# A change to a kernel

A Trainium2 kernel in Tile for eight cores. Each change is traced through the code before it is run; then its result is given, and at the end why.

## The inputs

From the reference program:

~~~python
kernel_name = 'mk_adj_ffn_d1_adj_256_b664ec'
~~~

The reference program's inputs, by name, type and shape, before any split over the cores:

~~~text
x: bfloat16 [3327, 256]
adj: bfloat16 [3327, 3327]
L0_gnn_W: bfloat16 [256, 256]
L0_gnn_We: bfloat16 [8, 1]
L0_gnn_be: bfloat16 [8]
L0_gnn_a_src: bfloat16 [8, 32]
L0_gnn_a_dst: bfloat16 [8, 32]
L0_gnn_Wr: bfloat16 [256, 256]
L0_gnn_br: bfloat16 [256]
L0_ffn_ln1_w: bfloat16 [256]
L0_ffn_ln2_w: bfloat16 [256]
L0_ffn_wq: bfloat16 [256, 256]
L0_ffn_wk: bfloat16 [128, 256]
L0_ffn_wv: bfloat16 [128, 256]
L0_ffn_wo: bfloat16 [256, 256]
L0_ffn_router_w: bfloat16 [8, 256]
L0_ffn_w1: bfloat16 [8, 682, 256]
L0_ffn_w2: bfloat16 [8, 256, 682]
L0_ffn_w3: bfloat16 [8, 682, 256]
~~~

## The kernel

This version passes the check below. Parts that the changes do not touch are left out, as marked.

~~~python
import ml_dtypes
import numpy as np
from concourse import mybir, bass
import concourse.tile as tile
F32, F16, BF16 = mybir.dt.float32, mybir.dt.float16, mybir.dt.bfloat16
U16, U32 = mybir.dt.uint16, mybir.dt.uint32
ALU = mybir.AluOpType
ACT = mybir.ActivationFunctionType
AX = mybir.AxisListType
N, NPAD, M, P, T, C = 3327, 3328, 416, 104, 4, 256
KS = 6
K1 = KS + 1
NV = 24
HID = 682
NKT = 26
# ... lines 16 to 44 left out
def kernel(tc, ins, outs):
# ... lines 46 to 50 left out
    V, S, G, PE, SY = nc.vector, nc.scalar, nc.gpsimd, nc.tensor, nc.sync
# ... lines 52 to 73 left out
    from contextlib import ExitStack
    with ExitStack() as st:
# ... lines 76 to 85 left out
        S.dma_start(out=wn[:], in_=ins["L0_gnn_W"][:, :].rearrange("(a p) c -> p a c", p=128))
        cp = ct("cp", [128, 128 + 128 + 2 * NV + 16 + CAP], F32)
        S.dma_start(out=cp[:], in_=cpack_d[:, :])
# ... lines 89 to 93 left out
        S.dma_start(out=asd[:, 0, :], in_=ins["L0_gnn_a_dst"][:, :].flatten().rearrange("(a p) -> p a", p=128))
        S.dma_start(out=asd[:, 1, :], in_=ins["L0_gnn_a_src"][:, :].flatten().rearrange("(a p) -> p a", p=128))
        iot = ct("iot", [P, CAP], F16)
        G.tensor_copy(iot[:], cp[0:P, 272 + 2 * NV:])
        idh = ct("idh", [128, 128], F16)
        G.tensor_copy(idh[:], ident)
        ltrb = ct("ltrb", [P, P], BF16)
        G.tensor_copy(ltrb[:], cp[0:P, 128:128 + P])
# ... lines 102 to 110 left out
        tiny = ct("tiny", [128, 1], F32)
        V.memset(tiny[:], 1e-20)
# ... lines 113 to 115 left out
        G.memset(ones_m[:], 1.0)
        zrow = ct("zrow", [1, 512], BF16)
        G.memset(zrow[:], 0.0)
# ... lines 119 to 121 left out
        G.memset(flg[:], 0.0)
        foff_t = ct("foff", [128, 20], F32)
        G.memset(foff_t[:], 0.0)
        G.memset(foff_t[:, 8:12], -float(NV))
        G.memset(foff_t[:, 12:16], -69.0)
        G.memset(foff_t[:, 16:17], 1.0 - CAP)
# ... lines 128 to 138 left out
        wqT = ct("wqT", [128, 2, 256], BF16)
        wqR = ct("wqR", [128, 2, 256], BF16)
        wkT = ct("wkT", [128, 2, 128], BF16)
        wkR = ct("wkR", [128, 2, 128], BF16)
# ... lines 143 to 145 left out
        vaug = ct("vaug", [128, NKT, 2, 192], F16)
        kall = ct("kall", [65, 2, NKT, 8, 16], F16)
        ko = ct("ko", [64, 2, M], F16)
        qa = ct("qa", [65, 4, M], F16)
# ... lines 150 to 153 left out
        def rsqrt_act(dst, src, eps, tmp):
            S.activation(tmp, src, ACT.Ln, bias=eps)
            S.activation(dst, tmp, ACT.Exp, scale=-0.5)
        def route(t, yT, pl_, pp_):
# ... lines 158 to 160 left out
            V.tensor_tensor(x2[:, t, :], ps[:], y[:, t, :], ALU.add)
# ... lines 162 to 166 left out
            V.scalar_tensor_tensor(sc[:, 0:1], m2[:, 0:1], m2[:, 0:1], m2[:, 1:2], ALU.mult, ALU.add)
# ... lines 168 to 170 left out
            S.copy(fl16[:, t, :], fl[:])
# ... lines 172 to 188 left out
            S.activation(ex[:], lg[:], ACT.Exp, bias=sm[:, 0:1], accum_out=sm[:, 1:2])
            ez = pl_.tile([P, 8], F32, name="ez")
            V.scalar_tensor_tensor(ez[:], lg[:], t8[:, 1:2], ex[:], ALU.is_ge, ALU.mult, accum_out=sm[:, 2:3])
            V.scalar_tensor_tensor(sm[:, 3:4], sm[:, 1:2], 1e-9, sm[:, 2:3], ALU.mult, ALU.add)
# ... lines 193 to 198 left out
        with ExitStack() as sa:
            pa = sa.enter_context(tc.tile_pool(name="pa", bufs=1))
            pk = sa.enter_context(tc.tile_pool(name="pk", bufs=2))
            pp = sa.enter_context(tc.tile_pool(name="ppA", bufs=1, space=bass.MemoryType.PSUM))
            adv = adj[0:3320, :].rearrange("(m r) c -> r m c", r=8)
            adt = [pa.tile([128, NPAD], BF16, name="adt%d" % t, tag="adt", bufs=3) for t in range(T)]
            for t in range(T):
                V.memset(adt[t][0:P, N:NPAD], 0.0)
            def load_adj(t):
                if t < 3:
                    SY.dma_start(out=adt[t][0:P, 0:N], in_=adv[bass.ds(pid, 1), t * P:(t + 1) * P, :].rearrange("o p c -> (o p) c"))
                else:
                    SY.dma_start(out=adt[t][0:103, 0:N], in_=adv[bass.ds(pid, 1), 312:415, :].rearrange("o p c -> (o p) c"))
                    SY.dma_start(out=adt[t][103:104, 0:N], in_=adj[bass.ds(lastr, 1), :])
            dmask = pa.tile([P, 8 * P], BF16, name="dmask")
            SY.dma_start(out=dmask[:], in_=dmask_d[bass.ds(pid, 1), :, :].rearrange("o p j -> (o p) j"))
# ... lines 215 to 239 left out
            G.tensor_copy(lnwf[:], lnw[:])
# ... lines 241 to 254 left out
            rope = ct("rope", [128, 2, M], F32)
            SY.dma_start(out=rope[:], in_=rope_d[bass.ds(pid, 1), :, :, :].rearrange("o p a m -> (o p) a m"))
            maskb = ct("maskb", [128, 16], BF16)
            SY.dma_start(out=maskb[:], in_=mask_d[bass.ds(pid, 1), :, :].rearrange("o p a -> (o p) a"))
            lal = ct("lal", [128, M], F32)
            SY.dma_start(out=lal[:], in_=lal_d[bass.ds(pid, 1), :].to_broadcast([128, M]))
            SY.dma_start(out=kall[64:65, :, :, :, :].rearrange("p g k r u -> p (g k r u)"), in_=mone_d[:, :])
            csel = ct("csel", [128, 3, 128], BF16)
            SY.dma_start(out=csel[:], in_=csel_d[:, :, :])
            keys = [pa.tile([P, NPAD], U32, name="key%d" % i) for i in range(2)]
            for i in range(2):
                kv16 = keys[i][:].bitcast(U16).rearrange("p (j two) -> p j two", two=2)
                G.iota(kv16[:, :, 0].rearrange("p (m r) -> p m r", r=8), pattern=[[1, M], [M, 8]], base=0, channel_multiplier=0,
                       allow_small_or_imprecise_dtypes=True)
            def transpose_to(dst_fn, src, nchunk, rows=128):
                for a in range(nchunk):
                    for ck in range(2):
                        ps = pp.tile([128, 128], BF16, name="ptr", tag="ptr", bufs=2)
# ... lines 273 to 277 left out
            def perm_dst(dst):
                def f(ps, ck, a):
                    S.copy(dst[:, ck, :].rearrange("p (d h) -> p h d", h=8)[:, a * 4:(a + 1) * 4, :],
                           ps[:].rearrange("p (h d) -> p h d", d=32))
                return f
            def plain_dst(dst):
                def f(ps, ck, a):
                    S.copy(dst[:, ck, a * 128:(a + 1) * 128], ps[:])
                return f
            def rot_transpose(dst, rot, src, nch):
                for ck in range(2):
                    ps = pp.tile([128, 2, 128], BF16, name="pdup", tag="ptr", bufs=2)
# ... lines 290 to 292 left out
                    S.copy(dst[:, ck, :], flat)
                    pv = flat.rearrange("p (h two d) -> p h two d", two=2, d=32)
                    rv = rot[:, ck, :].rearrange("p (h two d) -> p h two d", two=2, d=32)
                    for hf in range(2):
                        S.copy(rv[:, :, hf, :], pv[:, :, 1 - hf, :])
                    yield
            with tc.high_priority():
                for _ in transpose_to(perm_dst(WT), wn, 2):
# ... lines 301 to 306 left out
                for ck in range(2):
                    ps = pp.tile([128, 16], F32, name="pwsd", tag="ptr", bufs=2)
# ... lines 309 to 315 left out
                G.memset(pay[:, :, 1:3, 12:13], 0.0)
                Gts = [pa.tile([128, 2, K1, 272], U16, name="Gt%d" % i) for i in range(2)]
                for i in range(2):
                    G.memset(Gts[i][96:128, :, KS, :], 0)
                mv = pa.tile([P, T, 2], F32, name="mv")
                rs = pa.tile([P, T], F32, name="rs")
                for t in range(T):
                    bs = pk.tile([P, 6], F32, name="bs")
# ... lines 324 to 327 left out
                for t in range(T):
                    xn = pk.tile([P, C], F32, name="xn")
                    V.tensor_scalar(xn[:], xt[:, t, :], mv[:, t, 0:1], rs[:, t:t + 1], ALU.subtract, ALU.mult)
                    ps = pp.tile([128, 2, P], F32, name="pxn", tag="pxn" if t % 2 == 0 else "pst")
# ... lines 332 to 334 left out
                    S.copy(hi, ps[:])
                    V.tensor_tensor(xnT[:, 1, :, t * P:(t + 1) * P], ps[:], hi, ALU.subtract)
                def xn_matmul(ps, rhs, t, start, stop):
                    for i, (hl, ck) in enumerate(((0, 0), (0, 1), (1, 0), (1, 1))):
                        PE.matmul(ps, lhsT=xnT[:, hl, ck, t * P:(t + 1) * P], rhs=rhs[:, ck, :], start=start and i == 0, stop=stop and i == 3)
                for t in range(T):
                    ph = pp.tile([P, 272], F32, name="ph", tag="ph" if t % 2 == 0 else "pn")
                    xn_matmul(ph[:, 0:256], WT, t, True, True)
                    xn_matmul(ph[:, 256:272], wsd, t, True, True)
                    S.copy(hrow[:, t, 0:256].bitcast(F16), ph[:, 0:256])
                    S.copy(hrow[:, t, 256:272].bitcast(F32), ph[:, 256:264])
                    V.tensor_tensor(pay[:, t, :, 13:21], ph[:, 264:272].unsqueeze(1).to_broadcast([P, 3, 8]),
                                    beb[0:P, :].unsqueeze(1).to_broadcast([P, 3, 8]), ALU.add)
# ... lines 348 to 353 left out
            G.memset(sel[:, :, 1:3, 0:P], 0.0)
            G.memset(sel[:, :, 0, P:128], 0.0)
            G.tensor_copy(sel[:, :, 0, 0:P], ident[0:P, 0:P].unsqueeze(1).to_broadcast([P, T, P]))
            selb = pa.tile([P, T, 3, 128], BF16, name="selb")
            G.tensor_copy(selb[:, :, 0, :], sel[:, :, 0, :])
            G.memset(selb[:, :, 1:3, 0:P], 0.0)
            selTb = pa.tile([128, T, 2, P], BF16, name="selTb")
            NSEG = 8
            SEG = NPAD // NSEG
            B3 = [128, K1, 8]
            selT = pa.tile([128, T, P], F16, name="selT")
            zb = pa.tile([128, T, K1, 8], F32, name="zb")
            nov = pa.tile([P, T, 2], F32, name="nov")
            brp = pa.tile([1, 256], BF16, name="brp")
            xb = pa.tile([P, T, C], F32, name="xb")
            def weights():
                yield from rot_transpose(wkT, wkR, wkn, 1)
                yield from transpose_to(plain_dst(wvT), wvn, 1)
                yield from rot_transpose(wqT, wqR, wqn, 2)
                yield from transpose_to(plain_dst(woT), won, 2)
                for ck in range(2):
                    ps = pp.tile([128, 8], BF16, name="prw", tag="ptr", bufs=2)
                    PE.transpose(ps[:], rwn[:, ck * 128:(ck + 1) * 128], idb[0:8, 0:8])
                    S.copy(rwT[:, ck, :], ps[:])
                    yield
            def residual():
                S.copy(brp[:].rearrange("p (d h) -> p h d", h=8), brn[:].rearrange("p (h d) -> p h d", d=32))
                yield from transpose_to(perm_dst(WrT), wrn, 2)
                for u in range(T):
                    px = pp.tile([P, 256], F32, name="px", tag=("pxn", "pn", "ph", "ptr")[u], bufs=(1, 1, 1, 2)[u])
                    PE.matmul(px[:], lhsT=idb[0:P, 0:P], rhs=xt[:, u, :].rearrange("p (h d) -> p d h", h=8), start=True, stop=False)
                    PE.matmul(px[:], lhsT=ones_r[:, 0:P], rhs=brp[:], start=False, stop=False)
                    yield
                    for i, (hl, ck) in enumerate(((0, 0), (0, 1), (1, 0), (1, 1))):
                        PE.matmul(px[:], lhsT=xnT[:, hl, ck, u * P:(u + 1) * P], rhs=WrT[:, ck, :], start=False, stop=i == 3)
                        if i == 1:
                            yield
                    S.copy(xb[:, u, :].rearrange("p (h d) -> p d h", h=8), px[:].rearrange("p (d h) -> p d h", h=8))
                    yield
            def experts():
                for wi, w in enumerate(wexp):
                    dst = wpk[:, wi * 2 * HID:(wi + 1) * 2 * HID].rearrange("p (k f) -> p k f", k=2)
                    for ck in range(2):
                        for jj in range(0, 6, 3):
                            ps = pp.tile([128, 3, 128], BF16, name="pwt", tag="ptr", bufs=2)
                            tot = 0
                            for j in range(jj, jj + 3):
                                o, n = HCH[j]
                                PE.transpose(ps[:, j - jj, 0:n], w[0:n, j, ck * 128:(ck + 1) * 128], idb[0:n, 0:n])
                                tot += n
                            S.copy(dst[:, ck, jj * 128:jj * 128 + tot], ps[:].rearrange("p a b -> p (a b)")[:, 0:tot])
                            yield
                dst = wpk[:, 4 * HID:].rearrange("p (j c) -> p j c", c=C)
                for j in range(6):
                    o, n = HCH[j]
                    ps = pp.tile([128, 256], BF16, name="pw2", tag="ptr", bufs=2)
                    for a in range(2):
                        PE.transpose(ps[0:n, a * 128:(a + 1) * 128], w2[:, a, o:o + n], idb[:])
                    S.copy(dst[0:n, j, :], ps[0:n, :])
                    yield
            vvs = {}
            candk = pa.tile([P, T, NSEG * 8], F32, name="candk")
            topk = pa.tile([P, T, 3, 8], F32, name="topk")
            posk = pa.tile([P, T], F32, name="posk")
            ovk = pa.tile([P, T, 2], F32, name="ovk")
# ... lines 419 to 431 stand in the diff
                    S.copy(key[:, lo:hi].bitcast(BF16).rearrange("p (j two) -> p j two", two=2)[:, :, 1], adt[t][0:P, lo:hi])
                for sg in range(NSEG):
                    V.max(candk[:, t, sg * 8:(sg + 1) * 8], kf[:, sg * SEG:(sg + 1) * SEG])
                    yield
            def pick(t):
                cand, top = candk[:, t, :], topk[:, t, :, :]
                cand2 = pk.tile([P, NSEG * 8], F32, name="cand2")
                V.max(top[:, 0, :], cand)
                yield
                V.match_replace(cand2[:], top[:, 0, :], cand, -1e30)
                yield
                V.max(top[:, 1, :], cand2[:])
                yield
                ov = ovk[:, t, :]
                hi = top.rearrange("p a b -> p (a b)").bitcast(BF16)
                ovb = pk.tile([P, 2], BF16, name="ovb")
                V.tensor_scalar(ovb[:], hi[:, 2 * KS + 1:4 * KS + 2:2 * KS], 0.0, None, ALU.is_gt)
                ppos = pp.tile([P, 1], F32, name="ppos", tag="psm", bufs=2)
                for i in range(2):
                    PE.matmul(ppos[:], lhsT=ltrb[:], rhs=ovb[:, i:i + 1], start=(i == 0), stop=(i == 1))
                V.match_replace(cand2[:], top[:, 1, :], cand2[:], -1e30)
                yield
                V.tensor_copy(ov, ovb[:])
                V.max(top[:, 2, :], cand2[:])
                yield
                tf = top.rearrange("p a b -> p (a b)")[:, 0:3 * KS]
                V.tensor_copy(pay[:, t, :, 0:KS], tf.bitcast(U16).rearrange("p (s k two) -> p s k two", two=2, k=KS)[:, :, :, 0])
                V.tensor_scalar(pay[:, t, :, KS:2 * KS], tf.bitcast(BF16).rearrange("p (s k two) -> p s k two", two=2, k=KS)[:, :, :, 1],
                                0.0, None, ALU.max)
                for i in range(2):
                    V.tensor_scalar(sel[:, t, 1 + i, P:128], iotav[:, i, :], ppos[:, 0:1], ov[:, i:i + 1], ALU.is_equal, ALU.mult)
                pv = pp.tile([128, 21], F32, name="pv", tag="psm", bufs=2)
                for i in range(3):
                    PE.matmul(pv[:], lhsT=sel[:, t, i, :], rhs=pay[:, t, i, :], start=(i == 0), stop=(i == 2))
                S.copy(selb[:, t, 1:3, P:128], sel[:, t, 1:3, P:128])
                yield
                V.tensor_scalar(nov[:, t, :], ov, -1.0, 1e30, ALU.add, ALU.mult)
                yield
                yield
                idx = pk.tile([128, KS], U32, name="idx", bufs=T)
                V.tensor_copy(idx[:], pv[:, 0:KS])
                vv = pk.tile([128, K1 + 8], F32, name="vv", bufs=T)
                S.copy(vv[:], pv[:, KS:21])
                vvs[t] = vv
                S.copy(posk[:, t:t + 1], ppos[:])
                for k in range(KS):
                    G.indirect_dma_start(out=Gts[t // 2][:, t % 2, k, :], out_offset=None, in_=htab[:, :],
                                         in_offset=bass.IndirectOffsetOnAxis(ap=idx[:, k:k + 1], axis=0))
                pst = pp.tile([128, 3, P], F32, name="pst", tag="pst")
                for i in range(3):
                    PE.matmul(pst[:, 0, :], lhsT=selb[:, t, i, :], rhs=idb[0:P, 0:P], start=(i == 0), stop=(i == 2))
                for i in range(2):
                    PE.matmul(pst[:, 1 + i, :], lhsT=selb[:, t, 1 + i, :], rhs=idb[0:P, 0:P], start=True, stop=True)
                S.copy(selTb[:, t, :, :], pst[:, 1:3, :])
                S.copy(selT[:, t, :], pst[:, 0, :])
                yield
            def logits(t):
                vv = vvs[t]
                bias = pk.tile([128, K1], F32, name="bias")
                V.tensor_scalar(bias[:], vv[:, 0:K1], 0.0, -1e30, ALU.is_le, ALU.mult)
                z = zb[:, t, :, :]
                V.tensor_tensor(z, vv[:, 0:K1].unsqueeze(2).to_broadcast(B3), web[:].unsqueeze(1).to_broadcast(B3), ALU.mult)
                yield
                V.tensor_tensor(z, z, vv[:, K1:K1 + 8].unsqueeze(1).to_broadcast(B3), ALU.add)
                yield
                V.tensor_tensor(z, z, bias[:].unsqueeze(2).to_broadcast(B3), ALU.add)
                yield
            Gws, pns = {}, {}
            def combine_a(t):
                Gt = Gts[t // 2][:, t % 2, :, :]
                z2 = pk.tile(B3, F32, name="z2")
                zf = z2[:].rearrange("p k h -> p (k h)")
                V.tensor_tensor(z2[:], zb[:, t, :, :], Gt[:, :, 256:272].bitcast(F32), ALU.add)
# ... lines 505 to 507 left out
                zm = pk.tile([128, 8], BF16, name="zm")
                V.tensor_reduce(zm[:], z2[:].rearrange("p k h -> p h k"), AX.X, ALU.max)
                pmr = pp.tile([P, 2, 8], F32, name="pmr", tag="psm", bufs=2)
# ... lines 511 to 514 left out
                mt = pk.tile([P, 8], BF16, name="mt")
                V.scalar_tensor_tensor(mt[:], pmr[:, 0, :], nov[:, t, 0:1], zm[0:P, :], ALU.add, ALU.max)
                yield
                V.scalar_tensor_tensor(mt[:], pmr[:, 1, :], nov[:, t, 1:2], mt[:], ALU.add, ALU.max)
                pmt = pp.tile([128, 8], F32, name="pmt", tag="psm", bufs=2)
                for i in range(3):
                    PE.matmul(pmt[:], lhsT=selb[:, t, i, :], rhs=mt[:], start=(i == 0), stop=(i == 2))
                yield
                yield
                V.tensor_tensor(z2[:], z2[:], pmt[:].unsqueeze(1).to_broadcast(B3), ALU.subtract)
                Gw = pk.tile([128, K1, 264], F16, name="Gw")
                ze = Gw[:, :, 256:264]
                S.activation(ze, z2[:], ACT.Exp)
                yield
                yield
                V.tensor_tensor(Gw[:, :, 0:256].rearrange("p k (d h) -> p k d h", h=8),
                                Gt[:, :, 0:256].bitcast(F16).rearrange("p k (d h) -> p k d h", h=8),
                                ze.unsqueeze(2).to_broadcast([128, K1, 32, 8]), ALU.mult)
                Gws[t] = Gw
                yield
            def ksum(t):
                Gw = Gws[t]
                pn = pp.tile([P, 264], F32, name="pn", tag="pn" if t % 2 == 0 else "ph")
                for k in range(K1):
                    PE.matmul(pn[:], lhsT=selT[:, t, :], rhs=Gw[:, k, :], start=(k == 0), stop=(k == KS))
                    if k % 2 == 1:
                        yield
                pns[t] = pn
                yield
            def combine_b(t):
                pn = pns[t]
                rdn = pk.tile([P, 8], F32, name="rdn")
                V.reciprocal(rdn[:], pn[:, 256:264])
                yield
                xg = pk.tile([P, 256], F32, name="xg")
                V.tensor_tensor(xg[:].rearrange("p (d h) -> p d h", h=8), pn[:, 0:256].rearrange("p (d h) -> p d h", h=8),
                                rdn[:].unsqueeze(1).to_broadcast([P, 32, 8]), ALU.mult)
                yield
                x1v = x1[:, t, :].rearrange("p (h d) -> p d h", h=8)
                V.tensor_tensor(x1v, xg[:].rearrange("p (d h) -> p d h", h=8),
                                xb[:, t, :].rearrange("p (h d) -> p d h", h=8), ALU.add)
                yield
                bs = pk.tile([P, 6], F32, name="bs2")
                V.bn_stats(bs[:], x1[:, t, :])
                yield
                V.bn_aggr(mvs[:, t, :], bs[:])
                sc = pk.tile([P, 2], F32, name="sc")
                S.activation(sc[:, 1:2], mvs[:, t, 1:2], ACT.Ln, scale=1.0 + 1e-6, bias=eps11[0:P, :])
                S.activation(sc[:, 0:1], sc[:, 1:2], ACT.Exp, scale=-0.5)
                yield
                yield
                hh = pk.tile([P, C], F32, name="hh")
                V.tensor_scalar(hh[:], x1[:, t, :], mvs[:, t, 0:1], sc[:, 0:1], ALU.subtract, ALU.mult)
                ps = pp.tile([128, 2, P], F32, name="phh", tag="pxn" if t % 2 == 0 else "pst")
                for ck in range(2):
                    PE.transpose(ps[:, ck, :], hh[:, ck * 128:(ck + 1) * 128], ident[0:P, 0:P])
                for ck in range(2):
                    S.activation(hhT[:, ck, t * P:(t + 1) * P], ps[:, ck, :], ACT.Copy, scale=lnwf[:, 0, ck:ck + 1])
                for _ in range(4):
                    yield
                for ck in range(2):
                    V.scalar_tensor_tensor(hhL[:, ck, t * P:(t + 1) * P], ps[:, ck, :], lnwf[:, 0, ck:ck + 1], hhT[:, ck, t * P:(t + 1) * P],
                                           ALU.mult, ALU.subtract)
                    yield
            H = M // 2
            ksq = pa.tile([128, H], BF16, name="ksq")
            kr = pa.tile([128, 1], F32, name="kr")
# ... lines 582 to 638 stand in the diff
                    for g in gens + bg:
                        try:
                            next(g)
                        except StopIteration:
                            (gens if g in gens else bg).remove(g)
            def chain(*gens):
                for g in gens:
# ... lines 646 to 655 stand in the diff
                    drain(rg)
                    drain(pick(3), chain(logits(0), combine_a(0)))
                    drain(chain(logits(1), combine_a(1)), chain(logits(2), ksum(0)), bg=[wg])
# ... lines 659 to 669 stand in the diff
                    i2 = cc.remote_dma_broadcast_einops(vall.rearrange("p k c -> p (k c)"), vo.rearrange("p k c -> p (k c)"),
# ... lines 671 to 678 stand in the diff
            for lo in (0, 128):
                G.memset(vone[:, :, lo:lo + 64], 1.0)
            engs = (V.tensor_copy, G.tensor_copy, V.tensor_copy, V.tensor_copy, S.copy, G.tensor_copy, V.tensor_copy, V.tensor_copy)
            for r in range(8):
                engs[r](kall[0:64, :, :, r, :], kraw[:, r, :, :].rearrange("p g (k u) -> p g k u", u=16))
            V.tensor_copy(vaug[:, :, :, 64:128], vall.rearrange("p k (g d) -> p k g d", g=2))
            S.activation(sfin[:, 1, :], mvs[:, :, 1], ACT.Ln, bias=eps5[0:P, :])
            S.activation(sfin[:, 0, :], sfin[:, 1, :], ACT.Exp, scale=-0.5)
            V.scalar_tensor_tensor(sfin[:, 2, :], mvs[:, :, 0], -1.0, sfin[:, 0, :], ALU.mult, ALU.mult)
            for t in range(T):
                S.activation(y[:, t, :], x1[:, t, :], ACT.Identity, bias=sfin[:, 2, t:t + 1], scale=sfin[:, 0, t:t + 1])
            for t in range(T):
                V.tensor_reduce(flg[0:P, t:t + 1], candk[:, t, :].bitcast(BF16).rearrange("p (s k two) -> p s k two", k=8, two=2)[:, :, 7, 1], AX.X, ALU.max)
                V.tensor_copy(flg[0:P, 4 + t:5 + t], topk[:, t, :, :].rearrange("p a b -> p (a b)").bitcast(BF16)[:, 6 * KS + 1:6 * KS + 2])
                V.tensor_copy(ssk[:, t, :], pay[:, t, 0, 13:21])
            V.tensor_reduce(flg[0:P, 8:12], ovk[:], AX.X, ALU.add)
            V.tensor_tensor(flg[0:P, 8:12], flg[0:P, 8:12], posk[:], ALU.add)
        sw = st.enter_context(ExitStack())
        wall = sw.enter_context(tc.tile_pool(name="pwall", bufs=1)).tile([128, 8, WPK], BF16, name="wall")
        with ExitStack() as sb:
            pb = sb.enter_context(tc.tile_pool(name="pb", bufs=1))
            with tc.collective(replica_groups=GROUPS, shared_outs=[wall[:]], sems=1) as cc:
                i3 = cc.remote_dma_broadcast_einops(wall[:], wpk[:], remote_sem=cc.sems[0], repeat="R p f -> S p R f")
                cc.wait_inc(cc.sems[0], i3, acquire=[wall[:]])
            swx.close()
            pw = sb.enter_context(tc.tile_pool(name="pw", bufs=2))
            yT = pb.tile([128, 2, M], F16, name="yT")
            with tc.tile_pool(name="ppB2", bufs=3, space=bass.MemoryType.PSUM) as pp2, \
                    tc.tile_pool(name="ppB3", bufs=1, space=bass.MemoryType.PSUM) as pp3:
                def scores(kt, g, dst):
                    n = M - 16 * kt
                    for hh_ in range(2):
                        d = dst[:, hh_, :]
                        PE.matmul(d, lhsT=kall[:, g, kt, :, :].rearrange("p r u -> p (r u)"),
                                  rhs=qa[:, 2 * g + hh_, 16 * kt:M], start=True, stop=False)
                        PE.matmul(d[:, 0:16], lhsT=idb[:], rhs=maskb[:], start=False, stop=True)
                lds = []
                for g in range(2):
                    po = pp3.tile([128, 2, 512], F32, name="po", tag="po")
                    for a in range(NKT // 2):
                        pair = (a, NKT - 1 - a)
                        n0 = M - 16 * a
                        W2 = M + 16
                        ps = pp2.tile([128, 2, 512], F32, name="ps", tag="ps")
                        scores(pair[0], g, ps[:, :, 0:n0])
                        scores(pair[1], g, ps[:, :, n0:W2])
                        pt = pw.tile([128, 2, W2], BF16, name="pt2", bufs=3)
                        S.activation(pt[:], ps[:, :, 0:W2], ACT.Exp, scale=0.125)
                        for hh_ in range(2):
                            o = 64 if hh_ == 0 else 0
                            for i, (kt, lo, hi) in enumerate(((pair[0], 0, n0), (pair[1], n0, W2))):
                                PE.matmul(po[:, hh_, 16 * kt:M], lhsT=vaug[:, kt, g, o:o + 128], rhs=pt[:, hh_, lo:hi],
                                          start=(a == 0 and i == 0), stop=(a == NKT // 2 - 1 and i == 1))
                    ld = pw.tile([128, M], F32, name="ld")
                    rd = pw.tile([128, M], F32, name="rd")
                    S.activation(ld[0:64, :], po[64:128, 0, 0:M], ACT.Ln)
                    S.activation(ld[64:128, :], po[0:64, 1, 0:M], ACT.Ln)
                    S.activation(rd[:], ld[:], ACT.Exp, scale=-1.0)
                    lds.append(ld)
                    V.tensor_tensor(yT[0:64, g, :], po[0:64, 0, 0:M], rd[0:64, :], ALU.mult)
                    V.tensor_tensor(yT[64:128, g, :], po[64:128, 1, 0:M], rd[64:128, :], ALU.mult)
            for g in range(2):
                V.tensor_reduce(flg[:, 12 + g:13 + g], lds[g][:], AX.X, ALU.max)
                V.tensor_reduce(flg[:, 14 + g:15 + g], lds[g][:], AX.X, ALU.min, negate=True)
            with tc.tile_pool(name="ppB4", bufs=2, space=bass.MemoryType.PSUM) as pp4:
                for t in range(T):
                    route(t, yT, pw, pp4)
        with ExitStack() as sc_:
# ... lines 747 to 750 left out
            G.tensor_tensor(acc[:], x1[:], x2[:], ALU.add)
# ... lines 752 to 756 left out
            V.scalar_tensor_tensor(posm[:], pps[:], 1.0, msk[:], ALU.add, ALU.mult)
            V.tensor_scalar(posm[:], posm[:], -1.0, None, ALU.add)
            V.tensor_reduce(flg[0:P, 16:17], posm[:].rearrange("p t e -> p (t e)"), AX.X, ALU.max)
            fsum = pe_.tile([128, 20], F32, name="fsum")
            G.tensor_tensor(fsum[:], flg[:], foff_t[:], ALU.add)
            fmx = pe_.tile([128, 2], F32, name="fmx")
            V.tensor_reduce(fmx[:, 0:1], fsum[:, 0:16], AX.X, ALU.max)
            V.tensor_reduce(fmx[:, 1:2], fsum[:], AX.X, ALU.max)
# ... lines 765 to 769 left out
            G.tensor_copy(wt16[:], wts[:])
# ... lines 771 to 773 left out
            for e in range(8):
                V.tensor_tensor(Sel[:, e, :, :], posm[:, :, e:e + 1].to_broadcast([P, T, CAP]), iot[:].unsqueeze(1).to_broadcast([P, T, CAP]), ALU.is_equal)
                wv = wt16[:, :, e:e + 1]
                G.tensor_tensor(Selw[:, e, :, :], Sel[:, e, :, 0:128], wv.to_broadcast([P, T, 128]), ALU.mult)
                G.tensor_tensor(Selx[:, e // 4, :, e % 4, :], Sel[:, e, :, 128:CAP], wv.to_broadcast([P, T, CAP - 128]), ALU.mult)
# ... lines 779 to 781 left out
            def dispatch(e):
# ... lines 783 to 787 left out
                S.activation(xe[:, 0, :], px[:, 0, :], ACT.Copy, scale=lnwf[:, 1, 0:1])
                V.tensor_scalar(xe[:, 1, :], px[:, 1, :], lnwf[:, 1, 1:2], None, ALU.mult)
                return xe
            def combine(sw, ys, last):
# ... lines 792 to 795 left out
                S.copy(cw[:], pc[:])
# ... lines 797 to 800 left out
            for e in range(8):
# ... lines 802 to 816 left out
                py = ppc.tile([128, 2, C], F32, name="py", tag="py")
                for b, (lo, n2) in enumerate(((0, 128), (128, CAP - 128))):
                    for j in range(6):
                        n = HCH[j][1]
                        PE.matmul(py[0:n2, b, :], lhsT=hT[0:n, j, lo:lo + n2], rhs=w2v[0:n, j, :], start=(j == 0), stop=(j == 5))
# ... lines 822 to 824 left out
                S.copy(ys2[e // 4][32 * k:32 * k + 32, :], py[0:CAP - 128, 1, :])
# ... lines 826 to 833 left out
            V.tensor_reduce(fbad[:], pfl[:], AX.X, ALU.add)
# ... lines 835 to 837 left out
            V.tensor_tensor(fin[:], pacc[:], acc[:], ALU.add)
# ... lines 839 to 845 left out
        with tc.If(bad > 0), ExitStack() as sf:
            with tc.tile_pool(name="pf", bufs=1) as pf, tc.tile_pool(name="ppf", bufs=1, space=bass.MemoryType.PSUM) as ppf:
# ... lines 848 to 876 left out
                def logits(t):
# ... lines 878 to 881 left out
                    V.tensor_tensor(fz[:], fz[:], sdb[:].bitcast(F32), ALU.add)
                    V.tensor_tensor(fz[:], fz[:], ssk[:, t, :].unsqueeze(1).to_broadcast(B), ALU.add)
                    zf = fz[:].rearrange("p q h -> p (q h)")
                    V.scalar_tensor_tensor(zf, zf, 0.2, zf, ALU.mult, ALU.max)
                    V.tensor_tensor(fz[:], fz[:], ab[:].unsqueeze(2).to_broadcast(B), ALU.add)
                def chunk_max(i, n):
                    load_chunk(i, n, False)
                    for t in range(T):
                        logits(t)
                        V.tensor_reduce(fr[:], fz[:].rearrange("p q h -> p h q"), AX.X, ALU.max)
                        V.tensor_tensor(fmax[:, t, :], fmax[:, t, :], fr[:], ALU.max)
                def chunk_sum(i, n):
                    load_chunk(i, n, True)
                    for t in range(T):
                        logits(t)
                        V.tensor_tensor(fz[:], fz[:], fmax[:, t, :].unsqueeze(1).to_broadcast([P, 128, 8]), ALU.subtract)
                        S.activation(fz[:], fz[:], ACT.Exp)
                        V.tensor_reduce(fr[:], fz[:].rearrange("p q h -> p h q"), AX.X, ALU.add)
                        V.tensor_tensor(fden[:, t, :], fden[:, t, :], fr[:], ALU.add)
# ... lines 901 to 908 left out
                        V.tensor_tensor(fa, fa, pa2[:], ALU.add)
# ... lines 910 to 917 left out
                for t in range(T):
                    fa = fagg[:, t, :].rearrange("p (h d) -> p h d", h=8)
                    V.tensor_tensor(fa, fa, fden[:, t, :].unsqueeze(2).to_broadcast([P, 8, 32]), ALU.mult)
                    V.tensor_tensor(x1[:, t, :], x1[:, t, :], fagg[:, t, :], ALU.add)
# ... lines 922 to 935 left out
                    for ck in range(2):
                        hi = hhT[:, ck, t * P:(t + 1) * P]
                        S.activation(hi, ps[:, ck, :], ACT.Copy, scale=lnwf[:, 0, ck:ck + 1])
                        V.scalar_tensor_tensor(hhL[:, ck, t * P:(t + 1) * P], ps[:, ck, :], lnwf[:, 0, ck:ck + 1], hi, ALU.mult, ALU.subtract)
            pg = sf.enter_context(tc.tile_pool(name="pg", bufs=1))
            with tc.tile_pool(name="pf2", bufs=1) as pf, tc.tile_pool(name="ppf2", bufs=1, space=bass.MemoryType.PSUM) as ppf:
                vo = pf.tile([16, NKT, 128], F16, name="fvo")
                kraw = pf.tile([64, 8, 2, M], F16, name="fkraw")
                vall = pf.tile([128, NKT, 128], F16, name="fvall")
                t1 = pf.tile([128, M], F32, name="ft1")
                t2 = pf.tile([128, M], F32, name="ft2")
                def fproj(wt, wr, i, dst):
                    p1 = ppf.tile([128, 512], F32, name="fq1", tag="fq1")
                    p2 = ppf.tile([128, 512], F32, name="fq2", tag="fq2")
                    for w, p in ((wt, p1), (wr, p2)):
                        for j, (src, ck) in enumerate(((hhT, 0), (hhT, 1), (hhL, 0), (hhL, 1))):
                            PE.matmul(p[:, 0:M], lhsT=w[:, ck, i * 128:(i + 1) * 128], rhs=src[:, ck, :], start=(j == 0), stop=(j == 3))
                    V.tensor_tensor(t1[:], p1[:, 0:M], rope[:, 0, :], ALU.mult)
                    V.tensor_tensor(t2[:], p2[:, 0:M], rope[:, 1, :], ALU.mult)
                    for j in range(2):
                        V.tensor_tensor(dst[0:64, j, :], t1[64 * j:64 * j + 64, :], t2[64 * j:64 * j + 64, :], ALU.add)
                fproj(wkT, wkR, 0, ko[:])
                for kt in range(NKT):
                    pv = ppf.tile([16, 128], F32, name="fpv", tag="fpv")
                    for ck in range(2):
                        PE.matmul(pv[:], lhsT=hhT[:, ck, kt * 16:(kt + 1) * 16], rhs=wvT[:, ck, :], start=(ck == 0), stop=(ck == 1))
                    S.copy(vo[:, kt, :], pv[:])
                with tc.collective(replica_groups=GROUPS, shared_outs=[kraw[:], vall[:]], sems=2) as cc:
                    i1 = cc.remote_dma_broadcast_einops(kraw[:].rearrange("p r g m -> p r (g m)"), ko[:].rearrange("p g m -> p (g m)"),
                                                        remote_sem=cc.sems[0], repeat="R p f -> S p R f")
                    i2 = cc.remote_dma_broadcast_einops(vall[:].rearrange("p k c -> p (k c)"), vo[:].rearrange("p k c -> p (k c)"),
# ... lines 967 to 969 left out
                for i in range(2):
                    fproj(wqT, wqR, i, qa[:, 2 * i:2 * i + 2, :])
                V.memset(qa[64:65, :, :], 0.0)
# ... lines 973 to 976 left out
            with tc.tile_pool(name="pf3", bufs=2) as pf, tc.tile_pool(name="ppf3", bufs=2, space=bass.MemoryType.PSUM) as ppf, \
                    tc.tile_pool(name="ppf4", bufs=1, space=bass.MemoryType.PSUM) as ppg:
                mb = pf.tile([128, 2, M], BF16, name="fmb", bufs=1)
                def fscores(kt, g):
                    ps = ppf.tile([128, 2, 512], F32, name="fs", tag="fs")
                    for hh_ in range(2):
                        d = ps[:, hh_, 0:M - 16 * kt]
                        PE.matmul(d, lhsT=kall[:, g, kt, :, :].rearrange("p r u -> p (r u)"), rhs=qa[:, 2 * g + hh_, 16 * kt:M], start=True, stop=False)
                        PE.matmul(d[:, 0:16], lhsT=idb[:], rhs=maskb[:], start=False, stop=True)
                    return ps, M - 16 * kt
                for g in range(2):
                    for kt in range(NKT):
# ... lines 989 to 998 left out
                    V.tensor_reduce(mx[:], pt[:], AX.X, ALU.max)
                    dg = pf.tile([P, 8, P], BF16, name="fdg", bufs=1)
                    V.tensor_tensor(dg[:], idb[0:P, 0:P].unsqueeze(1).to_broadcast([P, 8, P]), mx[:].unsqueeze(2).to_broadcast([P, 8, P]), ALU.mult)
                    pn = ppf.tile([128, 2, 512], F32, name="fpn", tag="fs")
                    for hh_ in range(2):
                        PE.matmul(pn[0:1, hh_, 0:M], lhsT=ones_c[0:P, :], rhs=dg[:, 4 * hh_:4 * hh_ + 4, :], start=True, stop=True)
                    V.tensor_copy(qa[64:65, 2 * g:2 * g + 2, :], pn[0:1, :, 0:M])
                    po = ppg.tile([128, 2, 512], F32, name="fpo", tag="fpo")
                    for kt in range(NKT):
                        ps, n = fscores(kt, g)
                        pt2 = pf.tile([128, 2, M], F16, name="fpt2")
                        S.activation(pt2[:, :, 0:n], ps[:, :, 0:n], ACT.Exp, scale=0.125)
                        for hh_ in range(2):
                            o = 64 if hh_ == 0 else 0
                            PE.matmul(po[:, hh_, 16 * kt:M], lhsT=vaug[:, kt, g, o:o + 128], rhs=pt2[:, hh_, 0:n], start=(kt == 0), stop=(kt == NKT - 1))
                    rd = pf.tile([128, M], F32, name="frd", bufs=1)
                    S.activation(rd[0:64, :], po[64:128, 0, 0:M], ACT.Ln)
                    S.activation(rd[64:128, :], po[0:64, 1, 0:M], ACT.Ln)
                    S.activation(rd[:], rd[:], ACT.Exp, scale=-1.0)
                    V.tensor_tensor(yT[0:64, g, :], po[0:64, 0, 0:M], rd[0:64, :], ALU.mult)
                    V.tensor_tensor(yT[64:128, g, :], po[64:128, 1, 0:M], rd[64:128, :], ALU.mult)
            with tc.tile_pool(name="pf5", bufs=1) as pf, tc.tile_pool(name="ppf5", bufs=1, space=bass.MemoryType.PSUM) as ppf:
                for t in range(T):
                    route(t, yT, pf, ppf)
        with tc.If(badx > 0):
            with tc.tile_pool(name="pf6", bufs=1) as pf, tc.tile_pool(name="ppf6", bufs=2, space=bass.MemoryType.PSUM) as ppf:
# ... lines 1025 to 1030 left out
                V.tensor_tensor(x2[:], x1[:], x2[:], ALU.add)
                for e in range(8):
# ... lines 1033 to 1045 left out
                    for t in range(T):
# ... lines 1047 to 1050 left out
                        V.scalar_tensor_tensor(x2[:, t, :], py[:], wts[:, t, e:e + 1], x2[:, t, :], ALU.mult, ALU.add)
# ... lines 1052 to 1058 left out
~~~

## The check

Each version is built for the chip and then run in the instruction-level simulator with its race detector on. The run must end, and the outputs must be finite and agree with the reference within bounds. A version can fail by a data race, a semaphore race, a deadlock, NaN or inf, wrong values, a read of memory that it has not written, or a refusal by the build. The simulator fills memory that was never written with NaN and refuses most reads of bytes that still belong to an earlier tile. Tile gives a tile its slot at its first write; tiles of one tag take their slots in the order in which the code first writes them, while other ready work may be reordered; a deadlock over slots is found when the kernel is built.

## Change 1, to the kernel above

~~~diff
--- before.py
+++ after.py
@@ -419,13 +419,13 @@
             G.tensor_copy(pay[:, :, 0, 12], dgb[:])
             sfin = pa.tile([P, 3, T], F32, name="sfin")
             mvs = pa.tile([P, T, 2], F32, name="mvs")
+            def nodiag(t, eng):
+                win = adt[t][0:P, 8 * P * t:8 * P * (t + 1)]
+                eng.tensor_tensor(win, win, dmask[:], ALU.mult)
             def scan(t):
                 key = keys[t % 2]
-                win = adt[t][0:P, 8 * P * t:8 * P * (t + 1)]
-                if t >= 2:
-                    G.tensor_tensor(win, win, dmask[:], ALU.mult)
-                else:
-                    V.tensor_tensor(win, win, dmask[:], ALU.mult)
+                if t < 2:
+                    nodiag(t, V)
                 kf = key[:].bitcast(F32)
                 for q in range(4):
                     lo, hi = 2 * q * SEG, 2 * (q + 1) * SEG
@@ -582,57 +582,64 @@
             vo = keys[0][0:16, 0:NKT * 64].bitcast(F16).rearrange("p (k c) -> p k c", c=128)
             kraw = keys[1][0:64, :].bitcast(F16).rearrange("p (r g m) -> p r g m", r=8, g=2)
             vall = adt[1][:].bitcast(F16).rearrange("p (k c) -> p k c", c=128)
-            def proj(wt, wr, i, dst, lo):
-                p = pp.tile([128, 2, H], F32, name="pqk", tag="ptr", bufs=2)
+            rot = [adt[2][:].bitcast(F32)[:, 2 * H * n:2 * H * (n + 1)].rearrange("p (a m) -> p a m", a=2) for n in range(4)]
+            def proj(wt, wr, i, dst, lo, tn, tag="ptr", lag=0):
+                p = pp.tile([128, 2, H], F32, name="pqk", tag=tag, bufs=2 if tag == "ptr" else 1)
                 for b, w in enumerate((wt, wr)):
                     for j, (src, ck) in enumerate(((hhT, 0), (hhT, 1), (hhL, 0), (hhL, 1))):
                         PE.matmul(p[:, b, :], lhsT=w[:, ck, i * 128:(i + 1) * 128], rhs=src[:, ck, lo:lo + H], start=(j == 0), stop=(j == 3))
                     yield
-                t12 = pk.tile([128, 2, H], F32, name="t12")
-                V.tensor_tensor(t12[:], p[:], rope[:, :, lo:lo + H], ALU.mult)
+                for _ in range(lag):
+                    yield
+                t12 = rot[tn]
+                V.tensor_tensor(t12, p[:], rope[:, :, lo:lo + H], ALU.mult)
                 yield
                 for j in range(2):
                     (V, G)[j].tensor_tensor(dst[0:64, j, lo:lo + H], t12[64 * j:64 * j + 64, 0, :], t12[64 * j:64 * j + 64, 1, :], ALU.add)
                 return p
-            def kv(part):
+            def kproj(part, lag):
                 lo = part * H
-                p = yield from proj(wkT, wkR, 0, ko[:], lo)
+                p = yield from proj(wkT, wkR, 0, ko[:], lo, part, lag=lag)
                 if part == 0:
                     S.activation(ksq[:], p[:, 0, :], ACT.Square)
-                yield
-                for k0 in range(part * NKT // 2, (part + 1) * NKT // 2, 4):
-                    kn = min(4, (part + 1) * NKT // 2 - k0)
-                    pv = pp.tile([16, 4, 128], F32, name="pv", tag="ptr", bufs=2)
+                    yield
+                    psk = pp.tile([128, H], F32, name="psk", tag="psm", bufs=2)
+                    PE.matmul(psk[:], lhsT=csel[:, 2, :], rhs=ksq[:], start=True, stop=True)
+                    yield
+                    V.tensor_reduce(kr[:], psk[:], AX.X, ALU.add)
+                    S.activation(kr[:], kr[:], ACT.Ln, bias=tiny[:], scale=1.0 / (H * 64))
+                    yield
+                    yield
+                    V.tensor_scalar(kr[:], kr[:], 0.5, None, ALU.mult)
+                    yield
+            def vproj():
+                for n, k0 in enumerate(range(0, NKT, 4)):
+                    kn = min(4, NKT - k0)
+                    pv = pp.tile([16, 4, 128], F32, name="pv", tag=("ph", "pn")[n % 2])
                     for kk in range(kn):
                         for ck in range(2):
                             PE.matmul(pv[:, kk, :], lhsT=hhT[:, ck, (k0 + kk) * 16:(k0 + kk + 1) * 16], rhs=wvT[:, ck, :],
                                       start=(ck == 0), stop=(ck == 1))
-                    S.copy(vo[:, k0:k0 + kn, :], pv[:, 0:kn, :])
-                    yield
-                if part == 0:
-                    psk = pp.tile([128, H], F32, name="psk", tag="psm", bufs=2)
-                    PE.matmul(psk[:], lhsT=csel[:, 2, :], rhs=ksq[:], start=True, stop=True)
-                    V.tensor_reduce(kr[:], psk[:], AX.X, ALU.add)
-                    S.activation(kr[:], kr[:], ACT.Ln, bias=tiny[:], scale=1.0 / (H * 64))
-                    yield
-                    V.tensor_scalar(kr[:], kr[:], 0.5, None, ALU.mult)
-                    yield
-            def qs(part):
-                lo = part * H
-                for i in range(2):
-                    p = yield from proj(wqT, wqR, i, qa[:, 2 * i:2 * i + 2, :], lo)
-                    qsq = pk.tile([128, H], BF16, name="qsq")
-                    S.activation(qsq[:], p[:, 0, :], ACT.Square)
-                    yield
-                    psq = pp.tile([128, H], F32, name="psq", tag="psm", bufs=2)
-                    PE.matmul(psq[:], lhsT=csel[:, i, :], rhs=qsq[:], start=True, stop=True)
-                    lq = pk.tile([128, H], F32, name="lq")
-                    S.activation(lq[:], psq[:], ACT.Ln, bias=tiny[:])
-                    yield
-                    V.tensor_tensor(lq[:], lq[:], lal[:, lo:lo + H], ALU.add)
-                    for h in (2 * i, 2 * i + 1):
-                        S.activation(qa[64:65, h, lo:lo + H], lq[32 * h:32 * h + 1, :], ACT.Exp, scale=0.5, bias=kr[32 * h:32 * h + 1, :])
-                    yield
+                    if n % 2 == 0:
+                        S.copy(vo[:, k0:k0 + kn, :], pv[:, 0:kn, :])
+                    else:
+                        V.tensor_copy(vo[:, k0:k0 + kn, :], pv[:, 0:kn, :])
+                    yield
+            def qs(part, i):
+                lo, n = part * H, 2 * part + i
+                p = yield from proj(wqT, wqR, i, qa[:, 2 * i:2 * i + 2, :], lo, (n + 2) % 4, tag=("ptr", "ptr", "pxn", "pst")[n])
+                qsq = pk.tile([128, H], BF16, name="qsq", bufs=4)
+                S.activation(qsq[:], p[:, 0, :], ACT.Square)
+                yield
+                psq = pp.tile([128, H], F32, name="psq", tag=("psm", "psm", "ph", "pn")[n], bufs=2 if n < 2 else 1)
+                PE.matmul(psq[:], lhsT=csel[:, i, :], rhs=qsq[:], start=True, stop=True)
+                lq = pk.tile([128, H], F32, name="lq", bufs=4)
+                S.activation(lq[:], psq[:], ACT.Ln, bias=tiny[:])
+                yield
+                V.tensor_tensor(lq[:], lq[:], lal[:, lo:lo + H], ALU.add)
+                for h in (2 * i, 2 * i + 1):
+                    S.activation(qa[64:65, h, lo:lo + H], lq[32 * h:32 * h + 1, :], ACT.Exp, scale=0.5, bias=kr[32 * h:32 * h + 1, :])
+                yield
             def drain(*gens, bg=()):
                 gens, bg = list(gens), list(bg)
                 while gens:
@@ -646,10 +653,12 @@
                     yield from g
             for i in range(2):
                 S.copy(Gts[i][0:P, :, KS, :], hrow[:, 2 * i:2 * i + 2, :])
-            with tc.manual_schedule(engines={mybir.EngineType.DVE, mybir.EngineType.PE}):
+            with tc.manual_schedule(engines={mybir.EngineType.DVE, mybir.EngineType.PE, mybir.EngineType.Pool}):
                 wg, rg = chain(weights(), experts()), residual()
                 with tc.high_priority():
                     drain(scan(0))
+                    nodiag(2, G)
+                    nodiag(3, G)
                     drain(pick(0), scan(1))
                     drain(pick(1), scan(2), bg=[rg])
                     drain(pick(2), scan(3), bg=[rg])
@@ -659,11 +668,12 @@
                     SY.dma_start(out=xbase[:, :], in_=xb[:].rearrange("p t c -> p (t c)"))
                     drain(combine_a(2), combine_b(0), chain(logits(3), ksum(1)), bg=[wg])
                 drain(combine_a(3), combine_b(1), ksum(2), bg=[wg])
-                kg = kv(0)
+                kg, k1 = kproj(0, 3), chain(ksum(3), combine_b(3))
                 with tc.high_priority():
-                    drain(combine_b(2), chain(ksum(3), combine_b(3)), bg=[kg])
+                    drain(combine_b(2), bg=[k1])
+                    drain(k1, bg=[kg])
+                    drain(kproj(1, 0), vproj(), bg=[kg])
                     drain(kg)
-                    drain(kv(1))
                 with tc.collective(replica_groups=GROUPS, shared_outs=[kraw, vall], sems=2) as cc:
                     i1 = cc.remote_dma_broadcast_einops(kraw.rearrange("p r g m -> p r (g m)"), ko[:].rearrange("p g m -> p (g m)"),
                                                         remote_sem=cc.sems[0], repeat="R p f -> S p R f")
@@ -671,8 +681,7 @@
                                                         remote_sem=cc.sems[1], repeat="R u f -> S (R u) f")
                     cc.wait_inc(cc.sems[0], i1, acquire=[kraw])
                     cc.wait_inc(cc.sems[1], i2, acquire=[vall])
-                drain(qs(0))
-                drain(qs(1))
+                drain(qs(0, 0), qs(0, 1), qs(1, 0), qs(1, 1))
                 drain(wg)
             G.tensor_copy(vaug[0:1, 0, 0, 0:1], Gts[1][0:1, 1, KS - 1, 0:1])
             vone = vaug[:].rearrange("p k g d -> p (k g) d")
~~~

### Trace

1. The hunks, in order.
- `nodiag(t, eng)` takes over the window multiply. `scan` keeps it only for t < 2.
- `rot` makes four F32 views of `adt[2]`. `proj` gains `tn`, `tag` and `lag`, and its `t12` moves from pool `pk` to `rot[tn]`.
- `kv` splits into `kproj` (tags ptr, psm) and `vproj` (tags ph, pn).
- `qs(part, i)` becomes four generators on tags ptr, ptr, pxn, pst and psm, psm, ph, pn. `qsq` and `lq` get `bufs=4`.
- `manual_schedule` also lists Pool, and `nodiag(2, G)` and `nodiag(3, G)` follow `drain(scan(0))`.
- The tail of drains is reordered; `qs` runs as one four-way drain.

2. `nodiag`. For t=2 the window is columns 1664:2496, for t=3 it is 2496:3328, the same as in the old `scan`. In `scan(2)` and `scan(3)`, `S.copy(key..., adt[t][0:P, lo:hi])` now follows in code order, so the read-after-write edge on the tile remains. The operands are SBUF BF16, legal for GpSimd.

3. Can `nodiag(3, G)` block for ever? `adt` has `bufs=3`, so `adt[3]` takes the slot of `adt[0]`. `V.memset(adt[3]...)` and the load need the last reader of `adt[0]`, the copies in `scan(0)`, which come earlier in code than `nodiag(3, G)` and use ACT. Pool then stands at `nodiag(3)` until the load lands, and the gathers of `pick(0)` queue behind it. Does anything that frees `adt[0]` need those gathers? `scan(0)` uses only `adt[0]`, `dmask`, `key` and `candk`. The memset stands before the manual block and needs no Pool result. No cycle; only delay. The `load_adj` calls are in omitted lines, but every line from the start of the manual block on is printed up to the collective and has none, so they precede it.

4. `rot` bounds. `adt[2]` has 3328 BF16 = 6656 bytes per partition = 1664 F32. H = 208, 2H = 416, and n = 3 gives 1248:1664. It fits exactly. Each view becomes [128, 2, 208], matching `p[:]` and `rope[:, :, lo:lo+H]`. Partitions 104 to 127 were never filled by the load, but `V.tensor_tensor(t12, ...)` writes all 128 partitions before the adds read them.

5. Is `adt[2]` still this tile's data? Four tiles over three slots: only `adt[3]` reuses a slot, that of `adt[0]`. `adt[1]` is `vall`; `adt[2]` is separate. `scan(2)` is drained long before `kproj`. The tile is one and the same object, so WAR edges against the copies are tracked.

6. Reuse within `rot`: `kproj(0)` uses 0, `kproj(1)` uses 1; `qs` n = 0..3 uses (n+2)%4 = 2, 3, 0, 1. The n = 2 write to `rot[0]` follows the V and G adds of `kproj(0)` in code; the cross-engine WAR is on tile `adt[2]` and gets a semaphore from Tile. The V add's inputs both start at partition 0; the other add, starting at 64, is on GpSimd. The mixed-quadrant VectorE hang the Trainium skill describes has no first member here.

7. PSUM size and banks. The tags are ptr 2, psm 2, pxn, pst, ph, pn: eight banks in the printed lines. `pqk` is 2·208·4 = 1664 bytes, `psq` 832, `pv` 4·128·4 = 2048. Each fits one bank. Two groups in one `pqk` bank run one after the other (b = 0 ends before b = 1 starts), so the second clear of written-bits leaves finished data intact, as the Trainium skill states for `first_mm`. The same holds for `pv`, kk by kk.

8. Slot order on ph and pn. `ksum(2)` holds pn until `combine_b(2)` reads it; `ksum(3)` holds ph until `combine_b(3)`. `ksum(3)` needs ph from `ksum(1)`, whose reader `combine_b(1)` was drained a line earlier. `vproj` starts only after `drain(k1)`. Its n = 0, 2, 4, 6 use ph and n = 1, 3, 5 use pn; each copy is emitted before the yield, hence before the next first write of that tag. Last trip: k0 = 24, kn = 2, chunks 24 and 25, total 26.

9. Slot order on ptr. `kproj(0)` and `kproj(1)` hold one each; `wg` is not drained alongside them and always yields after its copy. `qs` n = 0 and 1 take the two ptr slots after `kproj` readers are emitted. n = 2 takes pxn, last read by `hhL` of `combine_b(2)`; n = 3 takes pst, last read by `combine_b(3)`. Both are finished. `psq` n = 2, 3 take ph and pn after `vproj`. In the reordered tail, PE's manual order contains no write waiting for a later-emitted reader.

10. Inputs of the projections. `kproj(0)` reads `hhT` and `hhL` columns 0:208, tiles t = 0, 1, drained before. `kproj(1)` and `vproj` read t = 2, 3 after `drain(combine_b(2))` and `drain(k1)`. `kg` may end inside an earlier drain; `drain(kg)` then meets StopIteration at once and removes it, without error.

11. `kr`. Reduce, Ln, half: emitted in sequence in `kproj(0)`, drained before `qs` reads `kr` as bias. `ko` parts 0 and 1 are both written before the broadcast.

12. `vo` lies in `keys[0]`, last used by `scan(2)`; `kraw` in `keys[1]`, last by `scan(3)`. `V.tensor_copy` from F32 PSUM to F16 SBUF is legal. Alternate S and V copies read different banks.

13. Space in `pk`: `t12` at two buffers, 3328 bytes, goes; two more `qsq` (832) and two more `lq` (1664) come. Growth is negative. With four `qs` in lockstep, four buffers of each suffice.

14. Pool in the manual list: does fixed Pool order cross the collective badly? Emission is gathers, `kproj` adds, collective, `qs` adds. Nothing the collective sends (`ko`, `vo`) needs a later Pool instruction, and `qs` adds behind a wait only delay. The order is the same on all cores. How the builder treats Pool's collective instructions in a manual block is not visible.

15. Weighing. No certain fault appears. The riskiest new accesses are the `rot` views over `adt[2]`, closed by the exact 1664 fit and by `adt[3]` taking the slot of `adt[0]`, and Pool's stand at `nodiag(3, G)`, closed by `drain(scan(0))` before it. The remaining doubt is a cycle from Pool's fixed order. The forecast is a pass.

Verdict before the run: it passes the check (chance of passing: 77 in 100).

### Result

The version passed the check.

## Why change 1 passed

A near version was refused by the build:

~~~text
ValueError: Not enough space for pool "pk" with 26.4375 kb per partition, max_allocated=0 in MemoryType.SB. There was 23.28125 kb per partition left
Pool allocated at kernel.py:228
~~~

From that version to this one:

~~~diff
--- before.py
+++ after.py
@@ -583,5 +583,6 @@
             kraw = keys[1][0:64, :].bitcast(F16).rearrange("p (r g m) -> p r g m", r=8, g=2)
             vall = adt[1][:].bitcast(F16).rearrange("p (k c) -> p k c", c=128)
-            def proj(wt, wr, i, dst, lo, tag="ptr", lag=0):
+            rot = [adt[2][:].bitcast(F32)[:, 2 * H * n:2 * H * (n + 1)].rearrange("p (a m) -> p a m", a=2) for n in range(4)]
+            def proj(wt, wr, i, dst, lo, tn, tag="ptr", lag=0):
                 p = pp.tile([128, 2, H], F32, name="pqk", tag=tag, bufs=2 if tag == "ptr" else 1)
                 for b, w in enumerate((wt, wr)):
@@ -591,6 +592,6 @@
                 for _ in range(lag):
                     yield
-                t12 = pk.tile([128, 2, H], F32, name="t12", bufs=4)
-                V.tensor_tensor(t12[:], p[:], rope[:, :, lo:lo + H], ALU.mult)
+                t12 = rot[tn]
+                V.tensor_tensor(t12, p[:], rope[:, :, lo:lo + H], ALU.mult)
                 yield
                 for j in range(2):
@@ -599,5 +600,5 @@
             def kproj(part, lag):
                 lo = part * H
-                p = yield from proj(wkT, wkR, 0, ko[:], lo, lag=lag)
+                p = yield from proj(wkT, wkR, 0, ko[:], lo, part, lag=lag)
                 if part == 0:
                     S.activation(ksq[:], p[:, 0, :], ACT.Square)
@@ -627,5 +628,5 @@
             def qs(part, i):
                 lo, n = part * H, 2 * part + i
-                p = yield from proj(wqT, wqR, i, qa[:, 2 * i:2 * i + 2, :], lo, tag=("ptr", "ptr", "pxn", "pst")[n])
+                p = yield from proj(wqT, wqR, i, qa[:, 2 * i:2 * i + 2, :], lo, (n + 2) % 4, tag=("ptr", "ptr", "pxn", "pst")[n])
                 qsq = pk.tile([128, H], BF16, name="qsq", bufs=4)
                 S.activation(qsq[:], p[:, 0, :], ACT.Square)
~~~

The easiest break is space in pool `pk`. The rule comes from the message: `pk` asked for 26.4375 kb per partition where 23.28125 kb was left, an excess of 3232 bytes.

The near version wrote `t12 = pk.tile([128, 2, H], F32, name="t12", bufs=4)`. With H = 208 one buffer is 2·208·4 = 1664 bytes, so four take 6656. This version writes `t12 = rot[tn]` and takes none of it from `pk`. The request falls from 27072 to 20416 bytes, under the 23840 that were left.

The same total follows from the code: the printed `pk` tiles of the near version, each buffer rounded up to a multiple of 32 bytes, add up to 27072 bytes. The older kernel held two `t12` buffers (3328 bytes); the two extra `qsq` buffers add 832 and the two extra `lq` buffers add 1664. Taking the near total apart, the older `pk` was 21248 bytes, which fits. The buffers raised to four for the four-way `qs` drain made the pool grow.

The borrowed bytes are sound by the code. `adt[2]` holds 3328 BF16 = 1664 F32, and four views of 416 fill it exactly. `V.tensor_tensor(t12, p[:], ...)` writes all 128 partitions before the adds read them. The `rot` accesses go through `adt[2]` itself, so its slot stays in use until the last of them.

The trace in hindsight. The forecast was right. Step 13 decided it: `t12` leaves with 3328 bytes and 2496 come, so `pk` shrinks by 832. The message agrees with these sizes: the printed `pk` tiles of the older kernel, each buffer rounded up to 32 bytes, come to 21248 bytes, and with the near version's two more `t12` buffers (3328) and the 2496 they make 27072 bytes, exactly 26.4375 kb. Step 4 then closes the replacement memory by its 1664 fit. Step 3 rested partly on left-out lines, the `load_adj` calls, placing them by elimination. Step 14 left open a cycle from Pool's fixed order; the build and the run settle that for the program, including how the builder treats Pool in the manual block. The pass settles nothing about the chip.

To carry over. When scratch moves out of a full pool into a dead tile, add the pool in bytes with every raised `bufs`, then check that the views end inside the old tile and that each is written over all the partitions later read.
